# A change to a kernel

A Trainium2 kernel in raw Bass. Each change is traced through the code before it is run; then its result is given, and at the end why.

## The inputs

The reference program's inputs, by name, type and shape:

~~~text
L0_attn_x: float32 [16, 1024, 512]
L0_attn_Wq: float32 [512, 512]
L0_attn_bq: float32 [512]
L0_attn_Wk: float32 [512, 512]
L0_attn_bk: float32 [512]
L0_attn_Wv: float32 [512, 512]
L0_attn_bv: float32 [512]
L0_attn_Wo: float32 [512, 512]
L0_attn_bo: float32 [512]
L0_ffn_gate_w: float32 [8, 512]
L0_ffn_w1: float32 [8, 512, 512]
L0_ffn_b1: float32 [8, 512]
L0_ffn_w2: float32 [8, 512, 512]
L0_ffn_b2: float32 [8, 512]
~~~

## The kernel

This version passes the check below. Parts that the changes do not touch are left out, as marked.

~~~python
from contextlib import ExitStack
import numpy as np
import concourse.bass as bass
import concourse.mybir as mybir
F32 = mybir.dt.float32
F32R = mybir.dt.float32r
I32 = mybir.dt.int32
ALU = mybir.AluOpType
ACT = mybir.ActivationFunctionType
AXX = mybir.AxisListType.X
P = 128
HEADS, HD = 16, 32
D = HEADS * HD
KD = D // P
HPG = P // HD
TPB = 4
BT = TPB * P
E = 8
EH = E // 2
DH = D // 2
HW = DH + EH
LN_EPS = 1e-5
DEN_EPS = 1e-6
CAPACITY_FACTOR = 1.25
CREDIT = 2
NBANK = 6
CHUNKS = {(0, 0): [("Q", 0)], (0, 1): [("K", 0)], (0, 2): [("Q", 1)],
          (1, 0): [("K", 1)], (1, 1): [("Q", 2)], (1, 2): [("K", 2)],
          (2, 0): [("K", 3)], (2, 1): [("Q", 3)], (2, 2): [("V", 0)],
# ... lines 30 to 35 stand in the diff
    uses = []
    for kind, j in CHUNKS[c, n]:
        uses += [(kind, j)] if kind != "V" else [("V", (j, 0)), ("V", (j, 1))]
    return uses
def ring_uses():
    uses = []
    for c in range(TPB):
        last = c == TPB - 1
        uses += [("T", c)] + chunk_of(c, 0)
        uses += [("R", g) for g in range(KD)] * last
        uses += chunk_of(c, 1) + scores_of((c + 1) % TPB) + chunk_of(c, 2) + [("DEN", 0)] * (c == TPB - 2)
        uses += [("O", (c, 0)), ("O", (c, 1)), ("SKIP", c)] + [("SKIP", TPB)] * last
    return uses
def ring_uses_alone():
    uses = [("T", 0)]
    for c in range(TPB):
        if c < TPB - 1:
            uses += scores_of(c + 1) + [("T", c + 1)]
# ... lines 54 to 56 left out
BANK = {u: n % NBANK for n, u in enumerate(USES)}
assert len(USES) % NBANK == 0
def part_of(kind, place):
    if kind == "S":
        return "proj" if place[0] == 0 else "attn"
    return "attn" if kind in ("T", "O") else "proj"
def uses_of(parts):
    if parts == ("attn",):
# ... lines 65 to 68 left out
ALL = ("attn", "proj", "turn")
class Step:
    def __init__(self, i, off, parts, base):
        self.i, self.off, self.parts, self.base = i, off, parts, base
    def has(self, part):
        return part in self.parts
    def lin(self, k, off, c=0):
# ... lines 76 to 92 left out
    def __init__(self, handle, credit=0):
        self.handle, self.credit = handle, credit
    def at(self, n):
        n = n + self.credit
        assert not isinstance(n, int) or n > 0, "a wait that holds from the start"
        return n
CHOOSE_STEPS, SHIFTED = 20, 2
def attention(nc, ctx, io, n_blocks, keepers, capacity):
    z_all, ident, ones, keep, any_kept = (keepers[n] for n in ("z_all", "ident", "ones", "keep", "any_kept"))
    x_t = io["x"].rearrange("(n p) d -> n p d", p=P)
    x_feat = io["x_t"].rearrange("(k p) t -> p k t", p=P)
    moments_dram = nc.dram_tensor("moments_rows", (2, P, TPB, 2), F32, kind="Internal").ap()
    out_t = io["out"].rearrange("(n p) d -> n p d", p=P)
    def sb(name, shape, dt=F32):
        return ctx.enter_context(nc.sbuf_tensor(name, shape, dt))[:]
    def ps(name, shape):
        return ctx.enter_context(nc.psum_tensor(name, shape, F32))[:]
    def sem(name, credit=0):
        return Sem(ctx.enter_context(nc.semaphore(name)), credit)
# ... lines 112 to 116 left out
    x_in = sb("x_in", [P, KD, BT])
    x_rows = sb("x_rows", [P, P, TPB, 2])
    xt = [sb(f"xt_{h}", [P, KD, BT], F32R) for h in ("hi", "lo")]
    q_raw = sb("q_raw", [P, KD, BT])
    q_div = sb("q_div", [P, 2, KD, BT])
    k_t = sb("k_t", [P, 2, KD, BT])
    k_sum = sb("k_sum", [P, KD, BT])
    k_carry = sb("k_carry", [P, KD])
    e_tmp = sb("e_tmp", [P, 2, BT])
    v_tok = sb("v_tok", [P, TPB, D])
# ... lines 127 to 132 stand in the diff
    rden_high = sb("rden_high", [P, BT // 2], F32R)
    rden = sb("rden", [P, BT // 2], F32R)
    lo_rows = sb("lo_rows", [P, 1])
    causal = sb("causal", [P, P])
    diag_blocks = sb("diag_blocks", [P, P])
    head_cols = sb("head_cols", [P, 2, HD])
    spread = sb("spread", [P, 2, KD, P], F32R)
    bias = sb("bias", [P, 2, KD])
    bias_n = sb("bias_n", [P, 2, KD])
    bv_row = sb("bv_row", [P, D])
    bo_row = sb("bo_row", [P, D])
    bo_col = sb("bo_col", [P, KD])
    gw = sb("gw", [P, KD, E])
    gw_bo = sb("gw_bo", [P, KD, E])
    g_sum = sb("g_sum", [P, E])
    g_bo = sb("g_bo", [P, E])
# ... lines 149 to 151 left out
    std0 = sb("std0", [P, TPB])
    stats1 = sb("stats1", [P, TPB, 6])
    mv1 = sb("mv1", [P, TPB, 2])
    var1 = sb("var1", [P, TPB])
    rstd1 = sb("rstd1", [P, TPB])
    gate_x = sb("gate_x", [P, 2, TPB, E])
    gate_o = sb("gate_o", [P, TPB, E])
    order = sb("order", [P, E])
    count = sb("count", [P, 2, E])
    z_a = sb("z_a", [P, TPB, E])
# ... lines 162 to 169 stand in the diff
    def repeat(ap, n):
        return ap.unsqueeze(1).to_broadcast([ap.shape[0], n, ap.shape[1]])
    stages = {"wq_t": q_raw, "wk_t": k_t[:, 0], "wv_t": v_tok, "wo_t": k_t[:, 1], "wo": q_div[:, 0]}
    split_of = {"wq_t": w_q, "wk_t": w_k, "wv_t": w_v, "wo_t": w_o}
    SPLITS = list(split_of)
    spread_f = s_mask[:, 0:2]
    low = k_tok[:, 0:2 * KD * HPG].rearrange("p (s g j) -> p s g j", s=2, g=KD)
    w_load = {name: sem(f"load_{name}") for name in stages}
    ready = {name: sem(f"ready_{name}") for name in SPLITS}
    col_load, row_load, ident_set, const_set = (sem("col_load"), sem("row_load"), sem("ident_set"),
                                                sem("const_set"))
    bias_set, high_split, gate_sums, gate_split = (sem("bias_set"), sem("high_split"), sem("gate_sums"),
                                                   sem("gate_split"))
    COLS, ROWS, BIASES, CONSTS = 4 * 16, 2 * 16, 3, 22 + E
    READY = {"wq_t": 1, "wk_t": 1, "wv_t": 2, "wo_t": 4}
# ... lines 185 to 204 left out
    def split_high(act, name):
        act.wait_ge(w_load[name].handle, 16)
        stage, parts = weights(name)
        act.activation(parts[0], stage, ACT.Copy).then_inc(high_split.handle, 1)
    def split_low(dve, name):
        dve.wait_ge(high_split.handle, SPLITS.index(name) + 1)
        stage, parts = weights(name)
        dve.tensor_tensor(parts[1], stage, parts[0].bitcast(F32), ALU.subtract).then_inc(ready[name].handle, 1)
    def split_gates(dve, name, gates, n):
        w = split_of[name]
        dve.tensor_copy(gates_of(w[0]), gates).then_inc(gate_split.handle, 1)
        dve.wait_ge(gate_split.handle, n + 1)
        dve.tensor_tensor(gates_of(w[1]), gates, gates_of(w[0].bitcast(F32)), ALU.subtract
                          ).then_inc(ready[name].handle, 1)
    def set_biases(dve):
        dve.wait_ge(col_load.handle, COLS)
        dve.tensor_scalar(bias_n, bias, -1.0, None, ALU.mult).then_inc(bias_set.handle, 1)
        dve.wait_ge(bias_set.handle, 1)
        dve.tensor_scalar(bias, bias, 1.0, None, ALU.add).then_inc(bias_set.handle, 1)
        dve.tensor_tensor(gw_bo, gw, over(bo_col, E), ALU.mult).then_inc(bias_set.handle, 1)
    def set_from_constants(dve):
        dve.wait_ge(const_set.handle, CONSTS)
        dve.tensor_copy(spread, spread_f).then_inc(bias_set.handle, 1)
        dve.tensor_reduce(lo_rows, low.rearrange("p s g j -> p (s g j)"), AXX, ALU.add
                          ).then_inc(bias_set.handle, 1)
# ... lines 230 to 239 stand in the diff
        pe.wait_ge(w_load["wo"].handle, 16)
        pe.wait_ge(bias_set.handle, BIASES)
        pe.wait_ge(const_set.handle, CONSTS)
        for k in range(KD):
            for f in range(KD):
                pe.matmul(num_ps[:, 0, k * E:(k + 1) * E], stages["wo"][:, f, k * P:(k + 1) * P],
# ... lines 246 to 252 stand in the diff
        pool.memset(neg_half, -0.5).then_inc(const_set.handle, 1)
        pool.memset(ident, 0.0).then_inc(const_set.handle, 1)
        pool.wait_ge(const_set.handle, 2)
        pool.affine_select(out=ident, in_=ident, compare_op=ALU.not_equal, fill=1.0, base=0,
                           pattern=[[-1, P]], channel_multiplier=1).then_inc(ident_set.handle, 1)
    def set_constants(pool):
        n = [2]
        def link(ins):
            ins.then_inc(const_set.handle, 1)
            n[0] += 1
            pool.wait_ge(const_set.handle, n[0])
        link(pool.memset(ones, 1.0))
# ... lines 265 to 268 left out
        v = diag_blocks.rearrange("p (j e) -> p j e", j=HPG)
        link(pool.affine_select(out=v, in_=v, compare_op=ALU.is_ge, fill=0.0, base=0,
                                pattern=[[-HD, HPG], [0, HD]], channel_multiplier=1))
        link(pool.affine_select(out=v, in_=v, compare_op=ALU.is_ge, fill=0.0, base=HD - 1,
                                pattern=[[HD, HPG], [0, HD]], channel_multiplier=-1))
        link(pool.memset(head_cols, 0.0))
        for s in range(2):
            for h in range(2):
                row = 2 * HPG * s + HPG * h
                link(pool.tensor_copy(head_cols[:, s, row:row + HPG], v[:, :, 0]))
        link(pool.memset(kv_diag, 0.0))
        link(pool.memset(spread_f, 0.0))
        link(pool.memset(low, 0.0))
        for s in range(2):
            v = spread_f[:, s].rearrange("p g (j e) -> p g j e", j=HPG)
            for h in range(2):
                base = -(2 * HPG * s + HPG * h)
                link(pool.affine_select(out=v, in_=v, compare_op=ALU.not_equal, fill=1.0, base=base,
                                        pattern=[[-HD, KD], [-1, HPG], [0, HD]], channel_multiplier=1))
            link(pool.affine_select(out=low[:, s], in_=low[:, s], compare_op=ALU.not_equal, fill=-1.0,
                                    base=base, pattern=[[-HD, KD], [-1, HPG]], channel_multiplier=1))
        for e in range(E):
            link(pool.memset(order[:, e:e + 1], float(E - e)))
        assert n[0] == CONSTS
        pool.wait_ge(row_load.handle, ROWS)
    full = [sem(f"ring_full{k}") for k in range(NBANK)]
    free = [sem(f"ring_free{k}", CREDIT) for k in range(NBANK)]
    x_load = [sem(f"x_load{c}") for c in range(TPB)]
    xf_load, rows_out, rows_load = sem("xf_load"), sem("rows_out"), sem("rows_load")
    res_load = [sem(f"res_load{n}") for n in range(2)]
    stored = [sem(f"stored{n}", 16) for n in range(2)]
    x_stat, x_aggr, x_var, x_rstd, x_centred, x_normed = (sem("x_stat"), sem("x_aggr"), sem("x_var"),
                                                          sem("x_rstd"), sem("x_centred"), sem("x_normed"))
    xt_hi, xt_lo, phi_relu, phi_exp = sem("xt_hi"), sem("xt_lo"), sem("phi_relu"), sem("phi_exp")
# ... lines 303 to 309 stand in the diff
    waited = {e.engine: sem(f"waited_{n}") for n, e in enumerate((nc.sync, nc.vector, nc.gpsimd))}
    def give(eng, *sems):
        for s in sems:
            eng.sem_inc(s.handle, s.credit)
    base_m1 = [int(k < TPB) for k in range(NBANK)]
    base_0 = [a + b for a, b in zip(base_m1, per_bank(("proj", "turn")))]
    def base_at(t):
        return [a + b * t for a, b in zip(base_0, per_bank(ALL))]
    def run(eng, body, after_first=lambda: None):
        body(Step(0, -2, ("turn",), [0] * NBANK))
        after_first()
        body(Step(0, -1, ("proj", "turn"), base_m1))
        for t in range(n_blocks - 2):
            body(Step(0, t, ALL, base_at(t)))
        t = n_blocks - 2
        body(Step(0, t, ("attn", "proj"), base_at(t)))
        body(Step(0, t + 1, ("attn",), [a + b for a, b in zip(base_at(t), per_bank(("attn", "proj")))]))
    def kv_before(st, c, each=1):
        par = st.off % 2
        per = 2 * TPB - 1
        return st.i * (per * each) + (st.off // 2 * per + TPB * par + c) * each
    def first_tile(st, c):
# ... lines 332 to 337 stand in the diff
    half = KD * BT // 2
    scratch = [buf.rearrange("p k t -> p (k t)")[:, h * half:(h + 1) * half] for buf in (x_in, k_sum)
               for h in range(2)]
    top_scratch = e_tmp[:, 0]
    assert n_blocks * TPB * E <= half and n_blocks * TPB <= BT
    PARTS = [(0, (n_blocks - 1) * TPB), ((n_blocks - 1) * TPB, n_blocks * TPB)]
    def exponential(act, m):
        a, b = PARTS[m]
        act.wait_ge(chosen.handle, m * CHOOSE_STEPS + SHIFTED)
        act.activation(z_all[:, a:b], z_all[:, a:b], ACT.Exp).then_inc(exp_done.handle, 1)
    block = ctx.enter_context(nc.Block())
    @block.sync
    def _(sp):
# ... lines 351 to 365 left out
        def spread_moments(st):
# ... lines 367 to 372 left out
            rows = moments_dram[a % 2].rearrange("(o p) c s -> o (p c s)", o=1).to_broadcast([P, P * TPB * 2])
            sp.dma_start(x_rows.rearrange("q p c s -> q (p c s)"), rows).then_inc(rows_load.handle, 16)
# ... lines 375 to 388 left out
        def body(st):
            t = st.off
            if not st.has("attn"):
# ... lines 392 to 419 left out
    def _(pe):
        def turn_first(c):
            pe.wait_ge(free[c].handle, free[c].at(0))
            pe.wait_ge(x_normed.handle, x_normed.at(c + 1))
            for k in range(KD):
                mm = pe.transpose(ring[:, c, k * P:(k + 1) * P], x_tok[:, c, k * P:(k + 1) * P], ident)
            mm.then_inc(full[c].handle, 1)
        def project(st, kind, g):
# ... lines 428 to 432 left out
            for k in range(KD):
                for a, b in ((0, 0), (0, 1), (1, 0)):
                    mm = pe.matmul(bank, w[a][:, k, g * P:(g + 1) * P], xt[b][:, k, :],
                                   start=n == 0, stop=n == 3 * KD - 1)
                    n += 1
            mm.then_inc(full[BANK[u]].handle, 1)
        def two_halves(st, kind, c, rows, w):
            for h in range(2):
# ... lines 441 to 444 left out
                for k in range(KD):
                    for a, b in ((0, 0), (0, 1), (1, 0)):
                        mm = pe.matmul(bank[:, 0:HW], rows[a](k), w[b][:, k, h, :],
                                       start=n == 0, stop=n == 3 * KD - 1)
                        n += 1
                mm.then_inc(full[BANK[u]].handle, 1)
        def chunk(st, c, m):
            for kind, j in CHUNKS[c, m]:
                if j == 0 and not st.has("attn"):
                    name = f"w{kind.lower()}_t"
                    pe.wait_ge(ready[name].handle, ready[name].at(READY[name]))
# ... lines 456 to 459 left out
        def denominators(st):
# ... lines 461 to 464 left out
            for g in range(KD):
                for s in range(2):
                    mm = pe.matmul(bank[g * HD:(g + 1) * HD, 0:BT // 2], head_cols[:, s],
                                   k_sum[:, g, s * BT // 2:(s + 1) * BT // 2], start=s == 0, stop=s == 1,
                                   tile_position=(0, g * HD))
            mm.then_inc(full[BANK[u]].handle, 1)
        def spread_reciprocals(st):
            pe.wait_ge(rden_parts.handle, rden_parts.at(st.lin(1, st.off + 1, 1)))
            for g in range(KD):
# ... lines 474 to 476 left out
                for s in range(2):
                    mm = pe.matmul(bank[:, s * BT // 2:(s + 1) * BT // 2], spread[:, s, g, :], rden,
                                   start=True, stop=True)
                mm.then_inc(full[BANK[u]].handle, 1)
        def scores(st, off, c):
            par, t = off % 2, slice(c * P, (c + 1) * P)
            for u in scores_of(c):
                pe.wait_ge(free[BANK[u]].handle, st.claimed(u))
            for g in range(KD):
                if c == 0:
                    pe.wait_ge(free[BANK[("R", g)]].handle, st.freed(("R", g)))
                for j, u in enumerate(scores_of(c)):
                    rows = slice(j * HD, (j + 1) * HD)
                    mm = pe.matmul(ring[:, BANK[u], g * P:(g + 1) * P], k_t[rows, par, g, t], q_div[rows, par, g, t],
                                   start=True, stop=True, skip_group_check=True, tile_position=(j * HD, 0))
                    if g == KD - 1:
                        mm.then_inc(full[BANK[u]].handle, 1)
        def turn_keys(st, c):
            u = ("T", c)
            pe.wait_ge(free[BANK[u]].handle, st.claimed(u))
            bank = ring[:, BANK[u]]
            for g in range(KD):
                mm = pe.transpose(bank[:, g * P:(g + 1) * P], k_t[:, st.off % 2, g, c * P:(c + 1) * P], ident)
            mm.then_inc(full[BANK[u]].handle, 1)
        def from_state(st, c):
# ... lines 502 to 523 stand in the diff
                return
            pe.wait_ge(free[BANK[("T", c)]].handle, st.freed(("T", c)))
# ... lines 526 to 535 stand in the diff
                for c in range(TPB):
                    turn_first(c)
                return
            for c in range(TPB):
                last = c == TPB - 1
                if attn and (proj or c == 0):
                    turn_keys(st, c)
                if c == 1 and not attn:
                    sum_gates(pe)
                if proj:
                    if c == 0 and not attn:
                        for k in range(TPB):
                            pe.wait_ge(free[k].handle, free[k].at(1))
                    elif c == 0:
                        pe.wait_ge(xt_lo.handle, xt_lo.at(TPB * (st.off + 1)))
                    chunk(st, c, 0)
                if last and proj:
                    spread_reciprocals(st)
                if proj:
                    chunk(st, c, 1)
                if attn:
                    if c == 0:
# ... lines 558 to 565 stand in the diff
                    scores(st, st.off + 1, 0)
                if proj:
                    chunk(st, c, 2)
                if c == TPB - 2 and proj:
                    denominators(st)
                if not proj and not last:
                    turn_keys(st, c + 1)
                if attn:
                    pe.wait_ge(o_lo.handle, o_lo.at(st.lin(TPB, st.off, c + 1)))
                    two_halves(st, "O", c, [lambda k, h=h: o_t[h][:, k, :] for h in range(2)], w_o)
        pe.wait_ge(ident_set.handle, 1)
        run(pe, body)
        pe.wait_ge(chosen.handle, chosen.at(2 * CHOOSE_STEPS))
        for m in range(2):
            mm = pe.matmul(ring[:, 0, 0:E], ones, count[:, m], start=m == 0, stop=m == 1)
        mm.then_inc(counted.handle, 1)
    @block.scalar
    def _(act):
# ... lines 584 to 594 left out
            act.wait_ge(phi_relu.handle, phi_relu.at(n))
            act.activation(e_tmp[:, m], e_tmp[:, m], ACT.Exp, scale=-1.0).then_inc(phi_exp.handle, 1)
        def split_first_high(c):
            act.wait_ge(full[c].handle, full[c].at(1))
            act.activation(xt[0][:, :, c * P:(c + 1) * P], ring[:, c].rearrange("p (k t) -> p k t", k=KD),
                           ACT.Copy).then_inc(xt_hi.handle, 1)
        def split_x_high(st, c):
            act.wait_ge(full[BANK[("V", (c, 1))]].handle, st.filled(("V", (c, 1))))
            act.wait_ge(x_normed.handle, x_normed.at(TPB * (st.off + 2) + c + 1))
            t = slice(c * P, (c + 1) * P)
# ... lines 605 to 615 stand in the diff
                    relu_exp(st, kind, j)
        def body(st):
            attn, proj, turns = (st.has(p) for p in ALL)
            if not attn and not proj:
                for c in range(TPB):
                    split_first_high(c)
                return
            for c in range(TPB):
                last = c == TPB - 1
                if attn:
                    u = ("T", c)
                    act.wait_ge(full[BANK[u]].handle, st.filled(u))
                    act.activation(k_tok, ring[:, BANK[u]], ACT.Copy).then_inc(free[BANK[u]].handle, 1)
                if last and turns:
                    split_x_high(st, 0)
                if c in (1, 2) and not attn:
                    split_high(act, ("wv_t", "wo_t")[c - 1])
                if proj:
                    chunk(st, c, 0)
                if last and turns:
                    split_x_high(st, 1)
                if proj:
                    chunk(st, c, 1)
                if last and turns:
                    split_x_high(st, 2)
                if c == 0 and not proj:
# ... lines 642 to 648 stand in the diff
                if c == TPB - 2 and proj:
                    u = ("DEN", 0)
                    act.wait_ge(full[BANK[u]].handle, st.filled(u))
                    act.activation(den, ring[:, BANK[u], 0:BT // 2], ACT.Copy,
                                   bias=DEN_EPS).then_inc(free[BANK[u]].handle, 1)
                    act.wait_ge(den_rec.handle, den_rec.at(st.lin(1, st.off + 1, 1)))
                    act.activation(rden_high, den, ACT.Copy).then_inc(rden_hi.handle, 1)
                if last and turns:
                    split_x_high(st, 3)
        def split_first():
# ... lines 659 to 665 left out
    def _(dve):
        def mask_scores(st, c):
            for j, u in enumerate(scores_of(c)):
                dve.wait_ge(full[BANK[u]].handle, st.filled(u))
                dve.tensor_tensor(s_mask[:, j], ring[:, BANK[u]].rearrange("p (g t) -> p g t", g=KD),
                                  repeat(causal, KD), ALU.mult).then_inc(free[BANK[u]].handle, 1)
        def phi(st, kind, g):
# ... lines 673 to 678 left out
            dve.scalar_tensor_tensor(out, bank, bias[:, m, g:g + 1], e_tmp[:, m], ALU.add, ALU.max).then_inc(free[BANK[u]].handle, 1)
        def key_sums(st, g):
# ... lines 681 to 685 left out
            dve.tensor_tensor_scan(k_sum[:, g], out, out, start, ALU.add, ALU.max).then_inc(k_scan.handle, 1)
            dve.wait_ge(k_scan.handle, k_scan.at(n))
            dve.tensor_copy(k_carry[:, g:g + 1], k_sum[:, g, BT - 1:BT]).then_inc(k_carried.handle, 1)
        def values(st, c):
            for h in range(2):
# ... lines 691 to 693 left out
                dve.tensor_tensor(v_tok[:, c, h * DH:(h + 1) * DH], bank[:, 0:DH],
                                  bv_row[:, h * DH:(h + 1) * DH], ALU.add)
# ... lines 696 to 703 left out
        def divide(st):
            for g in range(KD):
# ... lines 706 to 708 left out
                dve.tensor_tensor(q_div[:, (st.off + 1) % 2, g], bank, q_raw[:, g], ALU.mult).then_inc(free[BANK[u]].handle, 1)
        def normalise_first(c):
            if c == 0:
                dve.wait_ge(x_rstd.handle, x_rstd.at(1))
            dve.tensor_scalar(x_tok[:, c], x_tok[:, c], mv0[:, 0, c, 0:1], mv0[:, 0, c, 1:2],
                              ALU.subtract, ALU.mult).then_inc(x_normed.handle, 1)
        def split_first_low(c):
            dve.wait_ge(xt_hi.handle, xt_hi.at(c + 1))
            t = slice(c * P, (c + 1) * P)
            dve.tensor_tensor(xt[1][:, :, t], ring[:, c].rearrange("p (k t) -> p k t", k=KD),
                              xt[0].bitcast(F32)[:, :, t], ALU.subtract).then_inc(free[c].handle, 1)
        def split_x_low(st, c):
            dve.wait_ge(xt_hi.handle, xt_hi.at(TPB * (st.off + 2) + c + 1))
            t = slice(c * P, (c + 1) * P)
            dve.tensor_tensor(xt[1][:, :, t], x_in[:, :, t], xt[0].bitcast(F32)[:, :, t], ALU.subtract
                              ).then_inc(xt_lo.handle, 1)
        def moments(st, tiles):
            a = st.off + 2
            for c in tiles:
                dve.wait_ge(x_load[c].handle, x_load[c].at(st.lin(16, a, 16)))
                dve.bn_stats(stats[:, c], x_tok[:, c]).then_inc(x_stat.handle, 1)
            if tiles[0] == 0:
                dve.wait_ge(gx_done.handle, gx_done.at(st.lin(1, a - 1)))
            for c in tiles:
# ... lines 733 to 738 stand in the diff
            dve.wait_ge(res_bias.handle, res_bias.at(st.lin(TPB, st.off, c + 1)))
            for h in range(2):
                u = ("O", (c, h))
                dve.wait_ge(full[BANK[u]].handle, st.filled(u))
                bank = ring[:, BANK[u]]
                cols = slice(h * DH, (h + 1) * DH)
                dve.tensor_tensor(res[:, c % 2, cols], bank[:, 0:DH], res[:, c % 2, cols], ALU.add)
                dve.tensor_tensor(gate_o[:, c, h * EH:(h + 1) * EH], bank[:, DH:HW],
                                             g_bo[:, h * EH:(h + 1) * EH], ALU.add).then_inc(free[BANK[u]].handle, 1)
            dve.wait_ge(free[BANK[("O", (c, 1))]].handle, st.freed(("O", (c, 1))))
# ... lines 749 to 752 left out
        def choose(m, steps):
            a, b = PARTS[m]
            shape, n = [P, b - a, E], m * CHOOSE_STEPS
            z, top = z_all[:, a:b], top_scratch[:, 0:b - a]
            eq, key, left, picked = (w[:, 0:(b - a) * E].rearrange("p (t e) -> p t e", e=E) for w in scratch)
# ... lines 758 to 762 left out
            if 1 in steps:
                dve.tensor_tensor(z, z, top_wide, ALU.subtract).then_inc(chosen.handle, 1)
                dve.wait_ge(chosen.handle, n + 2)
            if 2 in steps:
                dve.wait_ge(exp_done.handle, m + 1)
                dve.tensor_reduce(top, z, AXX, ALU.add).then_inc(chosen.handle, 1)
# ... lines 769 to 793 left out
            if 11 in steps:
                dve.tensor_tensor(left, left, z, ALU.add).then_inc(chosen.handle, 1)
# ... lines 796 to 811 left out
            if 17 in steps:
                dve.tensor_tensor(picked, picked, eq, ALU.add).then_inc(chosen.handle, 1)
# ... lines 814 to 817 left out
            if 19 in steps:
                dve.tensor_reduce(count[:, m], picked.rearrange("p t e -> p e t"), AXX, ALU.add).then_inc(chosen.handle, 1)
                dve.wait_ge(chosen.handle, n + 20)
        def body(st):
            attn, proj, turns = (st.has(p) for p in ALL)
            if not attn:
                moments(st, range(TPB))
            if not attn and not proj:
# ... lines 826 to 830 left out
            for c in range(TPB):
                last = c == TPB - 1
                if c == 1 and not attn:
                    split_low(dve, "wv_t")
                    split_gates(dve, "wv_t", gw.rearrange("p k (h e) -> p (k h) e", h=2), 0)
                if c == 2 and not attn:
                    split_low(dve, "wo_t")
# ... lines 838 to 841 left out
                if c == 1 and attn and turns:
                    moments(st, (2, 3))
                if last and proj:
                    divide(st)
                if proj:
                    chunk(st, c, 1)
                if last and turns:
                    split_x_low(st, 0)
                    split_x_low(st, 1)
                if c == 0 and not proj:
                    dve.wait_ge(z_done.handle, z_done.at(st.lin(1, st.off)))
# ... lines 853 to 859 stand in the diff
                    mask_scores(st, c + 1)
                if last and proj:
                    mask_scores(st, 0)
                if last and turns:
                    split_x_low(st, 2)
                if c == 0 and attn and turns:
                    moments(st, (0, 1))
                if proj:
                    chunk(st, c, 2)
                    chunk_sums(st, c, 2)
# ... lines 870 to 879 left out
                if attn:
                    residual(st, c)
                if c == TPB - 2 and proj:
                    dve.wait_ge(rden_hi.handle, rden_hi.at(st.lin(1, st.off + 1, 1)))
                    dve.scalar_tensor_tensor(rden, rden_high.bitcast(F32), lo_rows, den,
                                             ALU.mult, ALU.add).then_inc(rden_parts.handle, 1)
# ... lines 886 to 893 left out
        give(dve, *free, o_lo, x1_stat)
# ... lines 895 to 898 left out
        dve.tensor_scalar(keep, ring[:, 0, 0:E], float(capacity), None, ALU.is_le).then_inc(chosen.handle, 1)
# ... lines 900 to 902 left out
    def _(pool):
        def rstds(st):
# ... lines 905 to 907 left out
            pool.tensor_scalar(var0[:, a % 2], mv0[:, a % 2, :, 1], LN_EPS, None, ALU.add).then_inc(x_var.handle, 1)
            pool.wait_ge(x_var.handle, x_var.at(st.lin(1, a, 1)))
            pool.tensor_tensor(mv0[:, a % 2, :, 1], var0[:, a % 2], neg_half, ALU.pow).then_inc(x_rstd.handle, 1)
        def normalise(st, c):
            n = TPB * (st.off + 1) + c + 1
            if c == 0:
                pool.wait_ge(xf_load.handle, xf_load.at(16 * KD * (st.off + 2)))
                pool.wait_ge(rows_load.handle, rows_load.at(16 * (st.off + 2)))
            x = x_in[:, :, c * P:(c + 1) * P]
            pool.tensor_tensor(x, x, repeat(x_rows[:, :, c, 0], KD), ALU.subtract).then_inc(x_centred.handle, 1)
            pool.wait_ge(x_centred.handle, x_centred.at(n))
            pool.tensor_tensor(x, x, repeat(x_rows[:, :, c, 1], KD), ALU.mult).then_inc(x_normed.handle, 1)
        def products(st, g):
            pool.wait_ge(k_carried.handle, k_carried.at(st.lin(KD, st.off + 1, g + 1)))
            pool.wait_ge(free[BANK[("Q", g)]].handle, st.freed(("Q", g)))
            pool.tensor_tensor(k_sum[:, g], k_sum[:, g], q_raw[:, g], ALU.mult).then_inc(prod.handle, 1)
        def linked(s, st, off, per):
            n = [0]
            def link(ins):
                n[0] += 1
                ins.then_inc(s.handle, 1)
                pool.wait_ge(s.handle, s.at(st.lin(per, off, n[0])))
            return link
        def gate_in(st):
            b = (st.off + 1) % 2
            link = linked(gx_link, st, st.off + 1, 3)
            pool.wait_ge(free[BANK[("V", (TPB - 1, 1))]].handle, st.freed(("V", (TPB - 1, 1))))
            pool.wait_ge(free[BANK[("V", (TPB - 1, 0))]].handle, st.freed(("V", (TPB - 1, 0))))
            link(pool.tensor_tensor(std0, var0[:, b], mv0[:, b, :, 1], ALU.mult))
            link(pool.tensor_tensor(gate_x[:, b], gate_x[:, b], over(std0, E), ALU.mult))
            link(pool.tensor_tensor(z_a, repeat(g_sum, TPB), over(mv0[:, b, :, 0:1], E), ALU.mult))
            pool.tensor_tensor(gate_x[:, b], gate_x[:, b], z_a, ALU.add).then_inc(gx_done.handle, 1)
        def logits(st):
# ... lines 941 to 946 left out
            link(pool.tensor_scalar(var1, mv1[:, :, 1], LN_EPS, None, ALU.add))
            link(pool.tensor_tensor(rstd1, var1, neg_half, ALU.pow))
            link(pool.tensor_tensor(z_b, repeat(g_sum, TPB), over(mv1[:, :, 0:1], E), ALU.mult))
            link(pool.tensor_tensor(z_b, gate_x[:, b], z_b, ALU.subtract))
            link(pool.tensor_tensor(z_b, z_b, gate_o, ALU.add))
            tiles = st.lin(TPB, st.off)
            link(pool.tensor_tensor(z_all[:, bass.ds(tiles, TPB), :], z_b, over(rstd1, E), ALU.mult))
# ... lines 954 to 959 left out
        def body(st):
            attn, proj, turns = (st.has(p) for p in ALL)
            if not attn and not proj:
                rstds(st)
                return
            for c in range(TPB):
                last = c == TPB - 1
                if proj:
                    chunk(st, c, 0)
                if attn:
                    pool.wait_ge(res_load[c % 2].handle, res_load[c % 2].at(st.lin(TPB // 2 * 16, st.off, (c // 2 + 1) * 16)))
                    pool.tensor_tensor(res[:, c % 2], res[:, c % 2], bo_row, ALU.add).then_inc(res_bias.handle, 1)
                if c == 1 and turns:
                    rstds(st)
                if c == 2 and turns:
                    normalise(st, 0)
                    normalise(st, 1)
                if proj:
                    chunk(st, c, 1)
                if proj:
                    chunk(st, c, 2)
                if c == 2 and turns:
                    normalise(st, 2)
                    normalise(st, 3)
                if last and proj:
                    gate_in(st)
                if last and attn:
                    logits(st)
        def set_rest():
            set_constants(pool)
        give(pool, z_done, gx_done)
        set_identity(pool)
        run(pool, body, set_rest)
def experts(nc, io, n_blocks, keepers):
    wts, keep, any_kept, moments, ident = (keepers[n] for n in ("z_all", "keep", "any_kept", "moments", "ident"))
    out_b = io["out"].rearrange("(n c p) d -> n p c d", c=TPB, p=P)
    with ExitStack() as ctx:
        def sb(name, shape, dt=F32):
            return ctx.enter_context(nc.sbuf_tensor(name, shape, dt))[:]
        def sem(name, credit=0):
            return Sem(ctx.enter_context(nc.semaphore(name)), credit)
# ... lines 1001 to 1007 left out
        wt = sb("e_wt", [P, TPB, E])
# ... lines 1009 to 1011 left out
        pt = ctx.enter_context(nc.psum_tensor("e_pt", [P, TPB, 512], F32))[:]
        ph = ctx.enter_context(nc.psum_tensor("e_ph", [P, 2, 512], F32))[:]
        py = ctx.enter_context(nc.psum_tensor("e_py", [P, 2, 512], F32))[:]
        x1_load, w_load = sem("e_x1_load"), [sem(f"e_w_load{n}") for n in range(2)]
        copied, normed = sem("e_copied"), sem("e_normed")
        turned, turned_out = sem("e_turned"), sem("e_turned_out", CREDIT)
        h_full, h_out = sem("e_h_full"), sem("e_h_out", CREDIT)
        y_full, y_bias, y_added = sem("e_y_full"), sem("e_y_bias"), sem("e_y_added", 2 * TPB)
        out_store, passed = sem("e_out_store", 16), {e.engine: sem(f"e_passed{n}") for n, e in
# ... lines 1021 to 1024 left out
        def over_experts(eng, i, body):
            with eng.Fori(0, E // 2) as j:
                for n in range(2):
                    body(n, i * (E // 2) + j + 1, j * 2 + n, i * E + j * 2 + n)
# ... lines 1029 to 1035 left out
        def _(sp):
            def body(i):
# ... lines 1038 to 1052 left out
                sp.wait_ge(y_added.handle, y_added.at((i + 1) * (E * TPB)))
# ... lines 1054 to 1061 left out
        def _(dve):
            def body(i):
# ... lines 1064 to 1067 left out
                dve.tensor_tensor(wt, wts[:, tiles, :], keep.unsqueeze(1).to_broadcast([P, TPB, E]),
# ... lines 1069 to 1071 left out
                for c in range(TPB):
                    dve.tensor_scalar(norm[:, c], acc[:, c], mom[:, c, 0:1], mom[:, c, 1:2],
                                                   ALU.subtract, ALU.mult).then_inc(normed.handle, 1)
                def add(n, uses, e, idx):
                    for c in range(TPB):
# ... lines 1077 to 1081 left out
                        dve.tensor_tensor(y_b, py[:, c % 2], b2[:, n], ALU.add).then_inc(y_bias.handle, 1)
                        dve.wait_ge(y_bias.handle, y_bias.at(m + 1))
                        dve.sem_inc(passed[dve.engine].handle, 1)
                        dve.scalar_tensor_tensor(acc[:, c], y_b, wt[:, c, bass.ds(e, 1)], acc[:, c],
                                                               ALU.mult, ALU.add).then_inc(y_added.handle, 1)
                over_experts(dve, i, add)
# ... lines 1088 to 1090 left out
        def _(pe):
            def body(i):
                for c in range(TPB):
# ... lines 1094 to 1096 left out
                    for k in range(KD):
                        mm = pe.transpose(pt[:, c, k * P:(k + 1) * P], norm[:, c, k * P:(k + 1) * P], ident)
                    mm.then_inc(turned.handle, 1)
                def expert(n, uses, e, idx):
                    for g in range(KD):
# ... lines 1102 to 1105 left out
                        for k in range(KD):
                            mm = pe.matmul(ph[:, g % 2], w1[:, n, k, g * P:(g + 1) * P], xt[:, k],
                                           start=k == 0, stop=k == KD - 1)
                        mm.then_inc(h_full.handle, 1)
                    pe.wait_ge(h_out.handle, h_out.at((idx + 1) * KD))
                    for c in range(TPB):
                        pe.wait_ge(y_added.handle, y_added.at(idx * TPB + c - 1))
                        for g in range(KD):
                            mm = pe.matmul(py[:, c % 2], hid[:, g, c * P:(c + 1) * P], w2[:, n, g],
                                           start=g == 0, stop=g == KD - 1)
                        mm.then_inc(y_full.handle, 1)
# ... lines 1117 to 1119 left out
        def _(act):
            def body(i):
                for c in range(TPB):
                    act.wait_ge(turned.handle, turned.at(i * TPB + c + 1))
                    act.activation(xt[:, :, c * P:(c + 1) * P],
                                                    pt[:, c].rearrange("p (k t) -> p k t", k=KD), ACT.Copy).then_inc(turned_out.handle, 1)
# ... lines 1126 to 1132 left out
def program(nc, io, n_tok):
    n_tiles = n_tok // P
    with ExitStack() as keep:
        def sb(name, shape, dt=F32):
            return keep.enter_context(nc.sbuf_tensor(name, shape, dt))[:]
        keepers = {"z_all": sb("z_all", [P, n_tiles, E]), "moments": sb("moments", [P, n_tiles, 2]),
                   "ident": sb("ident", [P, P]), "ones": sb("ones", [P, P]),
                   "keep": sb("keep", [P, E]), "any_kept": sb("any_kept", [P, 1], I32)}
        with ExitStack() as ctx:
            attention(nc, ctx, io, n_tok // BT, keepers, int(CAPACITY_FACTOR * n_tok / E))
        nc.all_engine_barrier()
        experts(nc, io, n_tok // BT, keepers)
def kernel(L0_attn_x, L0_attn_Wq, L0_attn_bq, L0_attn_Wk, L0_attn_bk, L0_attn_Wv, L0_attn_bv, L0_attn_Wo,
           L0_attn_bo, L0_ffn_gate_w, L0_ffn_w1, L0_ffn_b1, L0_ffn_w2, L0_ffn_b2):
    import concourse.bacc as bacc
    from concourse.bass_utils import run_bass_kernel_spmd
# ... lines 1149 to 1155 stand in the diff
              "w2_t": np.asarray(L0_ffn_w2).transpose(0, 2, 1), "b2": L0_ffn_b2}
    arrays = {f"in_{name}": np.ascontiguousarray(a) for name, a in arrays.items()}
    nc = bacc.Bacc("TRN2", target_bir_lowering=False, num_devices=1)
    io = {name[3:]: nc.dram_tensor(name, a.shape, mybir.dt.from_np(a.dtype), kind="ExternalInput").ap()
          for name, a in arrays.items()}
    io["out"] = nc.dram_tensor("out", (n_tok, D), F32, kind="ExternalOutput").ap()
    program(nc, io, n_tok)
    results = run_bass_kernel_spmd(nc, [arrays], core_ids=[0])
    return results.results[0]["out"].reshape(x.shape)
~~~

## The check

Each version is built for the chip and then run in the instruction-level simulator with its race detector on. The run must end, and the outputs must be finite and agree with the reference within bounds. A version can fail by a data race, a semaphore race, a deadlock, NaN or inf, wrong values, a read of memory that it has not written, or a refusal by the build. The simulator fills memory that was never written with NaN and refuses most reads of bytes that still belong to an earlier tile.

## Change 1, to the kernel above

~~~diff
--- before.py
+++ after.py
@@ -30,6 +30,9 @@
           (3, 0): [("V", 1)], (3, 1): [("V", 2)], (3, 2): [("V", 3)]}
 PHIS = [use for place in sorted(CHUNKS) for use in CHUNKS[place] if use[0] != "V"]
 PRODUCTS = {max(("Q", g), ("K", g), key=PHIS.index): g for g in range(KD)}
+HEADS_OF_PASSES = [(g, j) for a in range(2) for h in range(2) for g in (2 * a, 2 * a + 1) for j in (2 * h, 2 * h + 1)]
+NUM_ROWS = [((2 * a + col // 2) * HPG + 2 * h + col % 2) * HD + e for h in range(2) for a in range(2)
+            for col in range(HPG) for e in range(HD)]
 def scores_of(c):
     return [("S", (c, j)) for j in range(HPG)]
 def chunk_of(c, n):
@@ -127,6 +130,7 @@
     k_tok = sb("k_tok", [P, D])
     s_mask = sb("s_mask", [P, HPG, KD, P])
     kv_diag = sb("kv_diag", [P, KD, P])
+    kv_sum = sb("kv_sum", [P, KD, HD])
     o_t = [sb(f"o_{h}", [P, KD, P], F32R) for h in ("hi", "lo")]
     res = sb("res", [P, 2, D])
     den = sb("den", [P, BT // 2])
@@ -162,8 +166,10 @@
     z_b = sb("z_b", [P, TPB, E])
     neg_half = sb("neg_half", [P, TPB])
     ring = ps("ring", [P, NBANK, 512])
-    num_ps = ps("num_ps", [P, KD, P])
-    kv_ps = ps("kv_ps", [P, 512])
+    num_ps = ps("num_ps", [P, 2, 512])
+    num = num_ps[:, :, 0:2 * P]
+    kv_ps = num_ps[:, 0, 2 * P:2 * P + KD * HD]
+    o_wide = [o.rearrange("p (h g) t -> p h (g t)", h=2) for o in o_t]
     def over(ap, n):
         ap = ap if len(ap.shape) == 3 else ap.unsqueeze(2)
         return ap.to_broadcast([ap.shape[0], ap.shape[1], n])
@@ -230,10 +236,10 @@
         dve.wait_ge(bias_set.handle, BIASES + 2)
     def set_gates(dve):
         dve.wait_ge(gate_sums.handle, 1)
-        split_gates(dve, "wo_t", num_ps.rearrange("p g t -> p (g t)")[:, 0:KD * E].rearrange(
+        split_gates(dve, "wo_t", num_ps[:, 0, 0:KD * E].rearrange(
             "p (k e) -> p k e", e=EH), 1)
-        dve.tensor_copy(g_sum, kv_ps[:, 0:E]).then_inc(ready["wo_t"].handle, 1)
-        dve.tensor_copy(g_bo, kv_ps[:, E:2 * E]).then_inc(ready["wo_t"].handle, 1)
+        dve.tensor_copy(g_sum, num_ps[:, 1, 0:E]).then_inc(ready["wo_t"].handle, 1)
+        dve.tensor_copy(g_bo, num_ps[:, 1, E:2 * E]).then_inc(ready["wo_t"].handle, 1)
         dve.wait_ge(ready["wo_t"].handle, READY["wo_t"])
     def sum_gates(pe):
         pe.wait_ge(col_load.handle, COLS)
@@ -246,7 +252,7 @@
                           gw[:, f, :], start=f == 0, stop=f == KD - 1)
         for m, g in enumerate((gw, gw_bo)):
             for f in range(KD):
-                mm = pe.matmul(kv_ps[:, m * E:(m + 1) * E], ones, g[:, f, :],
+                mm = pe.matmul(num_ps[:, 1, m * E:(m + 1) * E], ones, g[:, f, :],
                                start=f == 0, stop=f == KD - 1)
         mm.then_inc(gate_sums.handle, 1)
     def set_identity(pool):
@@ -303,7 +309,7 @@
     k_scan, k_carried, prod = sem("k_scan"), sem("k_carried"), sem("prod")
     den_rec, rden_hi, rden_parts = sem("den_rec"), sem("rden_hi"), sem("rden_parts")
     summed = sem("summed")
-    kv_done, kv_masked = sem("kv_done"), sem("kv_masked")
+    kv_summed, kv_kept = sem("kv_summed"), sem("kv_kept")
     o_hi, o_lo, res_bias = sem("o_hi"), sem("o_lo", CREDIT), sem("res_bias")
     x1_stat, x1_aggr = sem("x1_stat", CREDIT), sem("x1_aggr")
     gx_link, gx_done, z_link, z_done = sem("gx_link"), sem("gx_done", CREDIT), sem("z_link"), sem("z_done", CREDIT)
@@ -332,6 +338,9 @@
         return st.off % 2 == 0 and c == 0
     def last_tile(st, c):
         return st.off % 2 == 1 and c == TPB - 1
+    def num_at(g, j):
+        rows = (2 * (g % 2) + j % 2) * HD
+        return num_ps[rows:rows + HD, j // 2, g // 2 * P:(g // 2 + 1) * P], rows
     def phi_index(kind, g):
         return PHIS.index((kind, g))
     chosen, exp_done, counted = sem("chosen"), sem("exp_done"), sem("counted")
@@ -502,22 +511,22 @@
             pe.wait_ge(o_lo.handle, o_lo.at(st.lin(TPB, st.off, c)))
             if first_tile(st, c):
                 return
-            pe.wait_ge(kv_masked.handle, kv_masked.at(kv_before(st, c, HPG)))
-            for g in range(KD):
-                for j in range(HPG):
-                    pe.matmul(num_ps[j * HD:(j + 1) * HD, g], kv_diag[:, g, j * HD:(j + 1) * HD],
-                              q_div[:, st.off % 2, g, c * P:(c + 1) * P],
-                              start=g == 0, stop=False, skip_group_check=True, tile_position=(0, j * HD))
+            pe.wait_ge(kv_kept.handle, kv_kept.at(kv_before(st, c, HPG)))
+            for g, j in HEADS_OF_PASSES:
+                rows = slice(j // 2 * 2 * HD, (j // 2 + 1) * 2 * HD)
+                out, col = num_at(g, j)
+                pe.matmul(out, kv_diag[rows, g, j * HD:(j + 1) * HD],
+                          q_div[rows, st.off % 2, g, c * P:(c + 1) * P],
+                          start=g < 2, stop=False, skip_group_check=True, tile_position=(j // 2 * 2 * HD, col))
         def from_tile(st, c):
             for u in scores_of(c):
                 n = st.freed(u) if c else st.before(BANK[u]) + CREDIT
                 pe.wait_ge(free[BANK[u]].handle, n)
-            for g in range(KD):
-                for j in range(HPG):
-                    col = (g * HPG + j) * HD
-                    mm = pe.matmul(num_ps[j * HD:(j + 1) * HD, g], v_tok[:, c, col:col + HD],
-                                   s_mask[:, j, g], start=first_tile(st, c) and g == 0,
-                                   stop=g == KD - 1, skip_group_check=True, tile_position=(0, j * HD))
+            for g, j in HEADS_OF_PASSES:
+                head = (g * HPG + j) * HD
+                out, col = num_at(g, j)
+                mm = pe.matmul(out, v_tok[:, c, head:head + HD], s_mask[:, j, g], start=first_tile(st, c) and g < 2,
+                               stop=g >= 2, skip_group_check=True, tile_position=(0, col))
             mm.then_inc(summed.handle, 1)
         def add_state(st, c):
             if last_tile(st, c):
@@ -526,10 +535,9 @@
             for g in range(KD):
                 for j in range(HPG):
                     cols = slice((g * HPG + j) * HD, (g * HPG + j + 1) * HD)
-                    mm = pe.matmul(kv_ps[j * HD:(j + 1) * HD, g * HD:(g + 1) * HD], k_tok[:, cols], v_tok[:, c, cols],
+                    pe.matmul(kv_ps[j * HD:(j + 1) * HD, g * HD:(g + 1) * HD], k_tok[:, cols], v_tok[:, c, cols],
                                    start=first_tile(st, c) and g == 0, stop=g == KD - 1, skip_group_check=True,
                                    tile_position=(0, j * HD))
-            mm.then_inc(kv_done.handle, 1)
         def body(st):
             attn, proj, turns = (st.has(p) for p in ALL)
             if not attn and not proj:
@@ -558,8 +566,8 @@
                         for k in banks_of("V"):
                             pe.wait_ge(free[k].handle, free[k].at(st.before(k)))
                     from_state(st, c)
+                    add_state(st, c)
                     from_tile(st, c)
-                    add_state(st, c)
                 if not last and attn:
                     scores(st, st.off, c + 1)
                 if last and proj:
@@ -605,11 +613,10 @@
             act.activation(xt[0][:, :, t], x_in[:, :, t], ACT.Copy).then_inc(xt_hi.handle, 1)
         def keep_state(st, c):
             if not last_tile(st, c):
-                act.wait_ge(kv_done.handle, kv_done.at(kv_before(st, c) + 1))
+                act.wait_ge(kv_summed.handle, kv_summed.at(kv_before(st, c) + 1))
                 for j in range(HPG):
                     rows = slice(j * HD, (j + 1) * HD)
-                    act.activation(kv_diag[rows, :, rows], kv_ps[rows, 0:KD * HD].rearrange("p (g e) -> p g e", g=KD),
-                                   ACT.Copy).then_inc(kv_masked.handle, 1)
+                    act.activation(kv_diag[rows, :, rows], kv_sum[rows], ACT.Copy).then_inc(kv_kept.handle, 1)
         def chunk(st, c, m):
             for kind, j in CHUNKS[c, m]:
                 if kind != "V":
@@ -642,7 +649,7 @@
                     exponential(act, 0)
                 if attn:
                     act.wait_ge(summed.handle, summed.at(st.lin(TPB, st.off, c + 1)))
-                    act.activation(o_t[0], num_ps, ACT.Copy).then_inc(o_hi.handle, 1)
+                    act.activation(o_wide[0], num, ACT.Copy).then_inc(o_hi.handle, 1)
                     keep_state(st, c)
                 if proj:
                     chunk(st, c, 2)
@@ -733,6 +740,14 @@
                 dve.wait_ge(x_stat.handle, x_stat.at(st.lin(TPB, a, c + 1)))
                 dve.sem_inc(waited[dve.engine].handle, 1)
                 dve.bn_aggr(mv0[:, a % 2, c], stats[:, c]).then_inc(x_aggr.handle, 1)
+        def sum_state(st, c):
+            if last_tile(st, c):
+                return
+            new = kv_ps.rearrange("p (g e) -> p g e", g=KD)
+            if first_tile(st, c):
+                dve.tensor_copy(kv_sum, new).then_inc(kv_summed.handle, 1)
+            else:
+                dve.tensor_tensor(kv_sum, new, kv_sum, ALU.add).then_inc(kv_summed.handle, 1)
         def residual(st, c):
             if c == 0:
                 dve.wait_ge(z_done.handle, z_done.at(st.lin(1, st.off)))
@@ -853,7 +868,8 @@
                     choose(0, range(SHIFTED))
                 if attn:
                     dve.wait_ge(o_hi.handle, o_hi.at(st.lin(TPB, st.off, c + 1)))
-                    dve.tensor_tensor(o_t[1], num_ps, o_t[0].bitcast(F32), ALU.subtract).then_inc(o_lo.handle, 1)
+                    dve.tensor_tensor(o_wide[1], num, o_wide[0].bitcast(F32), ALU.subtract).then_inc(o_lo.handle, 1)
+                    sum_state(st, c)
                 if proj:
                     chunk_sums(st, c, 1)
                 if not last and attn:
@@ -1149,7 +1165,7 @@
     x = np.asarray(L0_attn_x)
     n_tok = x.shape[0] * x.shape[1]
     arrays = {"x": x.reshape(n_tok, D), "x_t": x.reshape(n_tok, D).T, "wq_t": np.asarray(L0_attn_Wq).T, "wk_t": np.asarray(L0_attn_Wk).T,
-              "wv_t": np.asarray(L0_attn_Wv).T, "wo_t": np.asarray(L0_attn_Wo).T, "wo": np.asarray(L0_attn_Wo),
+              "wv_t": np.asarray(L0_attn_Wv).T, "wo_t": np.asarray(L0_attn_Wo).T[NUM_ROWS], "wo": np.asarray(L0_attn_Wo)[:, NUM_ROWS],
               "bq": L0_attn_bq, "bk": L0_attn_bk, "bv": L0_attn_bv, "bo": L0_attn_bo,
               "gate": np.asarray(L0_ffn_gate_w).T,
               "w1_t": np.asarray(L0_ffn_w1).transpose(0, 2, 1), "b1": L0_ffn_b1,
~~~

### Trace

1. Hunks in order.
- Constants: `HEADS_OF_PASSES` is the (g, j) order and `NUM_ROWS` a row permutation of 512.
- `kv_sum` is a new SBUF tensor [P, 4, 32].
- `num_ps` becomes [P, 2, 512], two banks. `num` is columns 0:256 of each bank. `kv_ps` is bank 0, columns 256:384. `o_wide` views `o_t` as [P, 2, 256].
- `set_gates` and `sum_gates`: the gate sums move to `num_ps[:, 1, 0:16]`.
- Semaphores `kv_done`, `kv_masked` become `kv_summed`, `kv_kept`.
- `num_at` gives the output slice and column tile.
- `from_state` uses 64-row contractions with `start=g < 2`. `from_tile` uses the new layout.
- `add_state` loses its increment, keeps its `start` flag, and now runs between `from_state` and `from_tile`.
- ACT: `keep_state` copies from `kv_sum`, and `o_wide[0]` is copied from `num`.
- DVE: new `sum_state` after the `o_lo` instruction.
- Host: `wo_t` rows and `wo` columns are permuted by `NUM_ROWS`.

2. PSUM space: `ring` 6 banks plus `num_ps` 2 banks is 8, as before (1 + 1). It fits exactly. `kv_sum` adds 512 bytes a partition.

3. Layout. `HEADS_OF_PASSES` begins (0,0),(0,1),(1,0),(1,1),(0,2),(0,3),(1,2),(1,3), then the same with g = 2, 3. `num_at(g, j)` gives bank h = j//2, columns (g//2)·128, partitions (2(g%2) + j%2)·32. For (1,3) that is bank 1, columns 0:128, partitions 96:128. `o_wide` maps bank h, column block a to `o_t` index k = 2h + a. `NUM_ROWS` loops h, a, col, e, so k = 2h + a too, and the head is g = 2a + col//2, j = 2h + col%2. For k = 2 (h = 1, a = 0), col = 3: g = 1, j = 3, which matches. `wo` carries the same permutation on its columns, which `sum_gates` slices by `k * P`. The layout is consistent.

4. Operands of `from_state`. For j = 2, `rows` is 64:128 and `kv_diag[64:128, g, 64:96]` holds the head's block in rows 64:96 with zeros from the memset in 96:128. `tile_position=(64, col)` matches the operands' start partition and the output's. Row tile 0 writes bank 0 only and row tile 64 writes bank 1 only. The Trainium skill, "PSUM — Partial Sum Buffer", forbids different row tiles in one bank at once, and these two use separate banks. The following `add_state` and `from_tile` matmuls start at row 0 with 128 rows; `from_tile` writes bank 1 only after 16 `add_state` matmuls and four of its own in bank 0. Whether the detector objects to that change of tile shape is not settled by printed lines.

5. Does DVE read `kv_ps` after PE has written it? `add_state` now precedes `from_tile`, whose last matmul carries `summed`. The Trainium skill, "TensorE: Matmul & The Clock Gate", states that matmuls start and end in program order, so `summed` covers the state matmuls. ACT waits `summed`, increments `o_hi`, DVE waits `o_hi`, then runs `sum_state`. The read is ordered after the write and after ACT's read of the bank.

6. Is that read ordered before the next tile's PE writes into bank 0? `from_state(c+1)` waits `o_lo`, which is incremented by the instruction before `sum_state`, so `o_lo` alone does not cover it. The next line waits `kv_kept.at(kv_before(st, c, HPG))`. For off = 0, c = 1 that is 4. ACT gives those four increments after `kv_summed >= kv_before(0,0) + 1 = 1`, which `sum_state` gives on completion. For off = 1, c = 0 the waits are `kv_kept >= 16` after `kv_summed >= 4`, and four sums have been made. For off = 1, c = 3 the wait is 28 after `kv_summed >= 7`. At off = 2, c = 0 (`first_tile`) the function returns before that wait, but the preceding last tile ran no `sum_state`, and `o_lo` covers the read of `num`. The counts hold at 7 sums per pair of blocks.

7. `kv_sum` hazards. The first tile writes it by `tensor_copy` before any read. The next `sum_state` follows the chain `kv_summed`, `kv_kept`, PE wait, `summed`, `o_hi`, so both DVE's earlier write and ACT's four reads are complete. ACT's overwrite of `kv_diag` follows `summed`, hence PE's reads. ACT's `keep_state` touches SBUF only, so it does not collide with DVE in bank 0. One PSUM input per DVE instruction, all starting at partition 0, is legal.

8. Does `kv_ps` hold the tile's own product or a running sum? `sum_state` adds `new` to `kv_sum`, so it needs the tile's product alone, yet `add_state` keeps `start=first_tile(st, c) and g == 0`. On a non-first tile, `from_state` runs first with `start=True` for (0,0),(0,1),(1,0),(1,1), in bank 0 on quadrants 0, 1, 2, 3. The PSUM page states that such a matmul clears the written-bits of the whole bank on its quadrant, columns 256:384 included. The `add_state` matmuls without `start` then find clear bits and overwrite, each (j, g) slice once. So `kv_ps` holds only this tile's product, and the simulator follows these bits.

9. Numerator bits on a non-first tile. Each bank × quadrant gets one `start` (g = 0 or 1, columns 0:128). The g ≥ 2 matmuls at columns 128:256 find clear bits and overwrite. `add_state` has no `start`, so it clears nothing. `from_tile` has no `start` and adds onto both blocks, whose bits are set. The sum is state term plus tile term.

10. First tile (off even, c = 0). `from_state` emits no matmul. `add_state` with g = 0 starts on quadrants j = 0..3 of bank 0; g = 1..3 overwrite. `from_tile` with `start` for g < 2 clears each bank × quadrant once, then g ≥ 2 overwrites. That clears the bits over `kv_ps` but not its data, which DVE then copies. Last tile: `add_state` returns, `from_tile` accumulates as in step 9. All three cases give the intended values.

11. `add_state` moved earlier. Its printed wait `free[BANK[("T", c)]]` for `k_tok` travels with it. It reads `v_tok`, for c = 0 behind the `banks_of("V")` waits that precede `from_state`. ACT's next overwrite of `k_tok` waits `full` of ("T", c+1), issued by PE later. The move closes.

12. `sum_gates`. Bank 0 groups are unchanged. In bank 1, two groups run one after the other at columns 0:8 and 8:16; the second `start` clears bits of a finished group only. DVE reads after `gate_sums`, and PE's first attention writes come a step later; the DVE copies precede the `values` increments that PE waits for at c = 0.

13. Weighing. No certain fault appears. The riskiest new access is DVE's read of `kv_ps` in `sum_state` against the next tile's `start` matmuls in the same bank; `pe.wait_ge(kv_kept.handle, kv_kept.at(kv_before(st, c, HPG)))` closes it. The remaining possibilities are a bank-conflict report at the tile-shape change of step 4 and a simulator objection to overwriting without `start`. The forecast is a pass.

Verdict before the run: it passes the check (chance of passing: 77 in 100).

### Result

The version passed the check. It also gave the right result on a Trainium2 chip.

## Why change 1 passed

A near version failed with a data race:

~~~text
PsumBankConflict: PSUM bank conflict (core 0): Activation READ(num_ps) and the earlier PE WRITE(num_ps) both use PSUM bank 6, partitions 0-31, and nothing orders them: the earlier instruction is PE instruction #321 and engine Activation is only synchronized with PE instructions through #308.
Prior Instruction I-1935 :  PE Matmult out=[dt.float32@num_ps_set+352:[[1024, 32], [1, 32]]] in=[dt.float32@v_tok_set+384:[[2048, 128], [1, 32]], dt.float32@k_tok_set+384:[[512, 128], [1, 32]]] start_tensor_calc=False stop_tensor_calc=True tile_size=(128, 32) tile_position=(0, 0) 
[cut]
~~~

From that version to this one (the hunks that bear on the fault; 7 others are left out):

~~~diff
--- before.py
+++ after.py
@@ -536,7 +536,7 @@
                 for j in range(HPG):
                     cols = slice((g * HPG + j) * HD, (g * HPG + j + 1) * HD)
-                    mm = pe.matmul(kv_ps[j * HD:(j + 1) * HD, g * HD:(g + 1) * HD], k_tok[:, cols], v_tok[:, c, cols],
-                                   start=False, stop=True, skip_group_check=True, tile_position=(0, j * HD))
-            mm.then_inc(kv_done.handle, 1)
+                    pe.matmul(kv_ps[j * HD:(j + 1) * HD, g * HD:(g + 1) * HD], k_tok[:, cols], v_tok[:, c, cols],
+                                   start=first_tile(st, c) and g == 0, stop=g == KD - 1, skip_group_check=True,
+                                   tile_position=(0, j * HD))
         def body(st):
             attn, proj, turns = (st.has(p) for p in ALL)
@@ -567,6 +567,6 @@
                             pe.wait_ge(free[k].handle, free[k].at(st.before(k)))
                     from_state(st, c)
+                    add_state(st, c)
                     from_tile(st, c)
-                    add_state(st, c)
                 if not last and attn:
                     scores(st, st.off, c + 1)
@@ -614,6 +614,8 @@
         def keep_state(st, c):
             if not last_tile(st, c):
-                act.wait_ge(kv_done.handle, kv_done.at(kv_before(st, c) + 1))
-                act.activation(kv_new, kv_ps.rearrange("p (g e) -> p g e", g=KD), ACT.Copy).then_inc(kv_copied.handle, 1)
+                act.wait_ge(kv_summed.handle, kv_summed.at(kv_before(st, c) + 1))
+                for j in range(HPG):
+                    rows = slice(j * HD, (j + 1) * HD)
+                    act.activation(kv_diag[rows, :, rows], kv_sum[rows], ACT.Copy).then_inc(kv_kept.handle, 1)
         def chunk(st, c, m):
             for kind, j in CHUNKS[c, m]:
~~~

The weakest place is the bank that `num` and `kv_ps` now share: `kv_ps` is `num_ps[:, 0, 256:384]`, and ACT and DVE read columns 0:256 of that bank. The Trainium skill, "PSUM — Partial Sum Buffer", states the deciding rule: two engines on one bank × quadrant collide even at different addresses.

The order `from_state`, `add_state`, `from_tile` keeps it right. `mm.then_inc(summed.handle, 1)` sits on the tile's last matmul into `num_ps`, and matmuls complete in program order, so ACT's wait on `summed` covers the state matmuls.

The near version ran `add_state` after `from_tile`. Its message names I-1935, a matmul of `k_tok` and `v_tok` at offset 352 = 256 + 3·32, so g = 3, j = 0, `start=False`. ACT was synchronized only through #308. Counting j = 0 as the 13th `add_state` matmul gives 308 + 13 = 321, so #308 is likely the `summed` carrier. The ACT read is likely the copy of `num` into `o_wide[0]`. The kernel before the change had the same order, protected by `kv_ps` owning a separate bank.

The reverse hazard, DVE's `sum_state` read against the next tile's matmuls, is closed by the `kv_kept` wait. Tile products stay separate because `start=g < 2` clears the bank's written-bits.

The trace in hindsight. The forecast was right. Step 5 decided it: with `add_state` ahead of `from_tile`, `summed` covers the state matmuls, the order the near version lacked. Steps 6 and 8 closed the other two risks; the counts 4, 16 and 28, and 7 sums per pair of blocks, recount correctly. One clause of step 4 is false: on the last tile of a pair of blocks `add_state` returns at once, so only four `from_tile` matmuls in bank 0, and no 16 `add_state` matmuls, stand before `from_tile` writes bank 1. Step 12 rested on left-out lines: the call site of `set_gates` and the increments of `values` are not printed. The pass settles both doubts of step 13: no conflict was reported at the tile-shape change, and overwriting without `start` was accepted. The chip run gave right values, though step 4 left the row-tile change in bank 1 unclosed.

To carry over. When a change packs two matmul outputs into one PSUM bank, check that the increment each ACT or DVE reader waits on covers the last matmul that writes that bank × quadrant, whatever the columns, and that the next writer waits for every reader.
